# First version of a hand-synchronised DLRM tower: embedding gathers, pairwise dot products and a three-layer perceptron across all five engines

A Trainium2 kernel in raw Bass, reviewed for correctness before it was run.

## The reference

~~~python
import numpy as np
import jax
import jax.numpy as jnp
def _softmax(x, axis=-1):
    return jax.nn.softmax(x, axis=axis)
def _gelu(x):
    return jax.nn.gelu(x, approximate=True)
def _silu(x):
    return jax.nn.silu(x)
def _sigmoid(x):
    return jax.nn.sigmoid(x)
def _layernorm(x, axis=-1, eps=1e-05):
    m = jnp.mean(x, axis=axis, keepdims=True)
    v = jnp.var(x, axis=axis, keepdims=True)
    return (x - m) / jnp.sqrt(v + eps)
def _scatter_add(tgt, idx, src, axis=0):
    return tgt.at[idx].add(src)
def _segment_sum(src, seg, n):
    return jax.ops.segment_sum(src, seg, n)
kernel_name = 'mk_dlrm_tower_d1_rec_r8_db30f1'
def setup_inputs(seed: int=0):
    np.random.seed(seed)
    _w = jnp.asarray
    def _rec_inputs():
        import jax
        import jax.numpy as jnp
        _tk = jax.random.key(seed)
        dense_ctx = jax.random.normal(jax.random.fold_in(_tk, 190), (512, 16), jnp.float32)
        ids = jnp.stack([jax.random.randint(jax.random.fold_in(_tk, 200 + f), (512,), 0, v, jnp.int32) for f, v in enumerate([1000, 1250, 1000, 1000, 1000, 1000, 1000, 12500, 1250, 1250, 1000, 12500, 1250, 1000, 1000, 1250, 1250, 1000, 1250, 1250, 1000, 12500, 1000, 1000, 1250, 1000, 1000, 12500, 1000, 1250, 1000, 1000])], axis=1)
        tbl_0 = 0.05 * jax.random.normal(jax.random.fold_in(_tk, 500 + 0), (1000, 256), jnp.float32)
        tbl_1 = 0.05 * jax.random.normal(jax.random.fold_in(_tk, 500 + 1), (1250, 256), jnp.float32)
        tbl_2 = 0.05 * jax.random.normal(jax.random.fold_in(_tk, 500 + 2), (1000, 256), jnp.float32)
        tbl_3 = 0.05 * jax.random.normal(jax.random.fold_in(_tk, 500 + 3), (1000, 256), jnp.float32)
        tbl_4 = 0.05 * jax.random.normal(jax.random.fold_in(_tk, 500 + 4), (1000, 256), jnp.float32)
        tbl_5 = 0.05 * jax.random.normal(jax.random.fold_in(_tk, 500 + 5), (1000, 256), jnp.float32)
        tbl_6 = 0.05 * jax.random.normal(jax.random.fold_in(_tk, 500 + 6), (1000, 256), jnp.float32)
        tbl_7 = 0.05 * jax.random.normal(jax.random.fold_in(_tk, 500 + 7), (12500, 256), jnp.float32)
        tbl_8 = 0.05 * jax.random.normal(jax.random.fold_in(_tk, 500 + 8), (1250, 256), jnp.float32)
        tbl_9 = 0.05 * jax.random.normal(jax.random.fold_in(_tk, 500 + 9), (1250, 256), jnp.float32)
        tbl_10 = 0.05 * jax.random.normal(jax.random.fold_in(_tk, 500 + 10), (1000, 256), jnp.float32)
        tbl_11 = 0.05 * jax.random.normal(jax.random.fold_in(_tk, 500 + 11), (12500, 256), jnp.float32)
        tbl_12 = 0.05 * jax.random.normal(jax.random.fold_in(_tk, 500 + 12), (1250, 256), jnp.float32)
        tbl_13 = 0.05 * jax.random.normal(jax.random.fold_in(_tk, 500 + 13), (1000, 256), jnp.float32)
        tbl_14 = 0.05 * jax.random.normal(jax.random.fold_in(_tk, 500 + 14), (1000, 256), jnp.float32)
        tbl_15 = 0.05 * jax.random.normal(jax.random.fold_in(_tk, 500 + 15), (1250, 256), jnp.float32)
        tbl_16 = 0.05 * jax.random.normal(jax.random.fold_in(_tk, 500 + 16), (1250, 256), jnp.float32)
        tbl_17 = 0.05 * jax.random.normal(jax.random.fold_in(_tk, 500 + 17), (1000, 256), jnp.float32)
        tbl_18 = 0.05 * jax.random.normal(jax.random.fold_in(_tk, 500 + 18), (1250, 256), jnp.float32)
        tbl_19 = 0.05 * jax.random.normal(jax.random.fold_in(_tk, 500 + 19), (1250, 256), jnp.float32)
        tbl_20 = 0.05 * jax.random.normal(jax.random.fold_in(_tk, 500 + 20), (1000, 256), jnp.float32)
        tbl_21 = 0.05 * jax.random.normal(jax.random.fold_in(_tk, 500 + 21), (12500, 256), jnp.float32)
        tbl_22 = 0.05 * jax.random.normal(jax.random.fold_in(_tk, 500 + 22), (1000, 256), jnp.float32)
        tbl_23 = 0.05 * jax.random.normal(jax.random.fold_in(_tk, 500 + 23), (1000, 256), jnp.float32)
        tbl_24 = 0.05 * jax.random.normal(jax.random.fold_in(_tk, 500 + 24), (1250, 256), jnp.float32)
        tbl_25 = 0.05 * jax.random.normal(jax.random.fold_in(_tk, 500 + 25), (1000, 256), jnp.float32)
        tbl_26 = 0.05 * jax.random.normal(jax.random.fold_in(_tk, 500 + 26), (1000, 256), jnp.float32)
        tbl_27 = 0.05 * jax.random.normal(jax.random.fold_in(_tk, 500 + 27), (12500, 256), jnp.float32)
        tbl_28 = 0.05 * jax.random.normal(jax.random.fold_in(_tk, 500 + 28), (1000, 256), jnp.float32)
        tbl_29 = 0.05 * jax.random.normal(jax.random.fold_in(_tk, 500 + 29), (1250, 256), jnp.float32)
        tbl_30 = 0.05 * jax.random.normal(jax.random.fold_in(_tk, 500 + 30), (1000, 256), jnp.float32)
        tbl_31 = 0.05 * jax.random.normal(jax.random.fold_in(_tk, 500 + 31), (1000, 256), jnp.float32)
        _rk = jax.random.fold_in(_tk, 7)
        W_top1 = 0.0441942 * jax.random.normal(jax.random.fold_in(_tk, 801), (512, 512), jnp.float32)
        W_top2 = 0.0441942 * jax.random.normal(jax.random.fold_in(_tk, 802), (512, 256), jnp.float32)
        W_top3 = 0.0625 * jax.random.normal(jax.random.fold_in(_tk, 803), (256, 1), jnp.float32)
        b_top1 = jnp.zeros((512,), jnp.float32)
        b_top2 = jnp.zeros((256,), jnp.float32)
        return (dense_ctx, ids, tbl_0, tbl_1, tbl_2, tbl_3, tbl_4, tbl_5, tbl_6, tbl_7, tbl_8, tbl_9, tbl_10, tbl_11, tbl_12, tbl_13, tbl_14, tbl_15, tbl_16, tbl_17, tbl_18, tbl_19, tbl_20, tbl_21, tbl_22, tbl_23, tbl_24, tbl_25, tbl_26, tbl_27, tbl_28, tbl_29, tbl_30, tbl_31, W_top1, b_top1, W_top2, b_top2, W_top3)
    dense_ctx, ids, tbl_0, tbl_1, tbl_2, tbl_3, tbl_4, tbl_5, tbl_6, tbl_7, tbl_8, tbl_9, tbl_10, tbl_11, tbl_12, tbl_13, tbl_14, tbl_15, tbl_16, tbl_17, tbl_18, tbl_19, tbl_20, tbl_21, tbl_22, tbl_23, tbl_24, tbl_25, tbl_26, tbl_27, tbl_28, tbl_29, tbl_30, tbl_31, W_top1, b_top1, W_top2, b_top2, W_top3 = _rec_inputs()
    def _L0_rec_setup():
        import jax, jax.numpy as jnp
        import numpy as np
        B, N, D = (1024, 32, 256)
        key = jax.random.key(seed)
        x = jax.random.normal(key, (B, N, D), dtype=jnp.float32)
        return {'x': x}
    _L0_rec_all = _L0_rec_setup()
    _L0_rec_in = {k: v for k, v in _L0_rec_all.items() if k in ()}
    del _L0_rec_all
    return {'dense_ctx': dense_ctx, 'ids': ids, 'tbl_0': tbl_0, 'tbl_1': tbl_1, 'tbl_2': tbl_2, 'tbl_3': tbl_3, 'tbl_4': tbl_4, 'tbl_5': tbl_5, 'tbl_6': tbl_6, 'tbl_7': tbl_7, 'tbl_8': tbl_8, 'tbl_9': tbl_9, 'tbl_10': tbl_10, 'tbl_11': tbl_11, 'tbl_12': tbl_12, 'tbl_13': tbl_13, 'tbl_14': tbl_14, 'tbl_15': tbl_15, 'tbl_16': tbl_16, 'tbl_17': tbl_17, 'tbl_18': tbl_18, 'tbl_19': tbl_19, 'tbl_20': tbl_20, 'tbl_21': tbl_21, 'tbl_22': tbl_22, 'tbl_23': tbl_23, 'tbl_24': tbl_24, 'tbl_25': tbl_25, 'tbl_26': tbl_26, 'tbl_27': tbl_27, 'tbl_28': tbl_28, 'tbl_29': tbl_29, 'tbl_30': tbl_30, 'tbl_31': tbl_31, 'W_top1': W_top1, 'b_top1': b_top1, 'W_top2': W_top2, 'b_top2': b_top2, 'W_top3': W_top3}
def reference(dense_ctx, ids, tbl_0, tbl_1, tbl_2, tbl_3, tbl_4, tbl_5, tbl_6, tbl_7, tbl_8, tbl_9, tbl_10, tbl_11, tbl_12, tbl_13, tbl_14, tbl_15, tbl_16, tbl_17, tbl_18, tbl_19, tbl_20, tbl_21, tbl_22, tbl_23, tbl_24, tbl_25, tbl_26, tbl_27, tbl_28, tbl_29, tbl_30, tbl_31, W_top1, b_top1, W_top2, b_top2, W_top3):
    import jax
    import jax.numpy as jnp
    def _L0_rec_ref(x):
        import jax, jax.numpy as jnp
        import numpy as np
        B, N, D = (1024, 32, 256)
        b, n, d = x.shape
        iu, ju = jnp.triu_indices(n, k=1)
        dots = jnp.einsum('bnd,bmd->bnm', x, x)
        return dots[:, iu, ju]
    e = jnp.stack([tbl_0[ids[:, 0]], tbl_1[ids[:, 1]], tbl_2[ids[:, 2]], tbl_3[ids[:, 3]], tbl_4[ids[:, 4]], tbl_5[ids[:, 5]], tbl_6[ids[:, 6]], tbl_7[ids[:, 7]], tbl_8[ids[:, 8]], tbl_9[ids[:, 9]], tbl_10[ids[:, 10]], tbl_11[ids[:, 11]], tbl_12[ids[:, 12]], tbl_13[ids[:, 13]], tbl_14[ids[:, 14]], tbl_15[ids[:, 15]], tbl_16[ids[:, 16]], tbl_17[ids[:, 17]], tbl_18[ids[:, 18]], tbl_19[ids[:, 19]], tbl_20[ids[:, 20]], tbl_21[ids[:, 21]], tbl_22[ids[:, 22]], tbl_23[ids[:, 23]], tbl_24[ids[:, 24]], tbl_25[ids[:, 25]], tbl_26[ids[:, 26]], tbl_27[ids[:, 27]], tbl_28[ids[:, 28]], tbl_29[ids[:, 29]], tbl_30[ids[:, 30]], tbl_31[ids[:, 31]]], axis=1)
    z = _L0_rec_ref(e)
    z = z.reshape(z.shape[0], -1)
    h = jnp.concatenate([z, dense_ctx], axis=1)
    h = jnp.maximum(h @ W_top1 + b_top1, 0.0)
    h = jnp.maximum(h @ W_top2 + b_top2, 0.0)
    y = h @ W_top3
    return y
_drawn_inputs = setup_inputs
def setup_inputs(seed=0):
    import zlib
    import numpy as np
    out = dict(_drawn_inputs(seed))
    spreads = {'b_top1': (0.0, 0.1), 'b_top2': (0.0, 0.1)}
    factors = {}
    for name, (base, spread) in spreads.items():
        noise = np.random.default_rng([zlib.crc32(name.encode()), seed]).standard_normal(out[name].shape)
        drawn = base * np.exp(spread * noise) if base else spread * noise
        out[name] = jnp.asarray(drawn.astype(out[name].dtype))
    for name, factor in factors.items():
        out[name] = (out[name] * factor).astype(out[name].dtype)
    return out
~~~

## The kernel

A first version; none has passed the check yet.

The kernel gathers 32 embeddings per sample so that four samples fill the 128 partitions. It transposes them on the PE, forms each group's Gram matrix, and scatters the diagonal blocks into `dots`, laid out as the contraction operand of the first dense layer. The upper triangle is selected by zero weights in a rearranged `w1`, and the dense context takes the unused j=0 row. VectorE and ScalarE share the PSUM evacuation, and explicit semaphores pipeline eight quads in each of four batches while the next batch's gathers run ahead.

~~~python
import numpy as np
FIELDS = 32
DIM = 256
SAMPLES = 512
DENSE = 16
HIDDEN1 = 512
HIDDEN2 = 256
P = 128
SPG = P // FIELDS
BATCH = 128
BATCHES = SAMPLES // BATCH
GROUPS = BATCH // SPG
QUAD = 4
QUADS = GROUPS // QUAD
HALF = GROUPS // 2
CHUNKS = DIM // P
JO = FIELDS // SPG
M1 = HIDDEN1 // P
M2 = HIDDEN2 // P
def build_program(nc, tables, ids, limits, dense_t, w1_in, b1_in, w2_in, b2_in, w3_in, y_out):
    from contextlib import ExitStack
    import concourse.bass as bass
    import concourse.mybir as mybir
    fp32 = mybir.dt.float32
    int32 = mybir.dt.int32
    ALU = mybir.AluOpType
    ACT = mybir.ActivationFunctionType
    with ExitStack() as ctx:
        def sbuf(name, shape, dtype=fp32):
            return ctx.enter_context(nc.sbuf_tensor(name, shape, dtype))
        def psum(name, shape):
            return ctx.enter_context(nc.psum_tensor(name, shape, fp32))
        def sem(name):
            return ctx.enter_context(nc.semaphore(name))
        ids_sb = sbuf("ids_sb", [P, SAMPLES // SPG], int32)
        limits_sb = sbuf("limits_sb", [P, 2])
        rows = [sbuf(f"rows{h}", [P, HALF], int32) for h in range(2)]
        emb = sbuf("emb", [P, GROUPS, DIM])
        embT = sbuf("embT", [P, 2, CHUNKS, QUAD, P])
        dots = sbuf("dots", [P, JO, SAMPLES])
        ident = sbuf("ident", [P, P])
        w1 = sbuf("w1", [P, JO, HIDDEN1])
        w2 = sbuf("w2", [P, M1, HIDDEN2])
        w3 = sbuf("w3", [P, M2])
        b1 = sbuf("b1", [P, M1])
        b2 = sbuf("b2", [P, M2])
        h1T = sbuf("h1T", [P, M1, BATCH])
        h2T = sbuf("h2T", [P, M2, BATCH])
        y_sb = sbuf("y_sb", [1, SAMPLES])
        embT_ps = [[psum(f"embT_ps{r}{c}", [P, QUAD, P]) for c in range(CHUNKS)] for r in range(2)]
        gram_ps = [psum(f"gram_ps{r}", [P, QUAD, P]) for r in range(2)]
        mlp_ps = [psum(f"mlp_ps{r}", [P, QUAD, P]) for r in range(2)]
        h1_ps = [ps[:, 0, :] for ps in (*mlp_ps, *gram_ps)]
        h2_ps = [ps[:, 0, :] for ps in mlp_ps]
        y_ps = mlp_ps[0][0:1, 0, :]
        ids_here = sem("ids_here")
        limits_here = sem("limits_here")
        dense_here = sem("dense_here")
        w1_here = sem("w1_here")
        w2_here = sem("w2_here")
        small_here = [sem(n) for n in ("w3_here", "b1_here", "b2_here")]
        pad_zeroed = sem("pad_zeroed")
        ident_zeroed = sem("ident_zeroed")
        ident_ready = sem("ident_ready")
        rows_ready = sem("rows_ready")
        half_begun = sem("half_begun")
        emb_here = [sem(f"emb_here{n}") for n in range(QUADS)]
        transposed = sem("transposed")
        embT_dve = sem("embT_dve")
        embT_act = sem("embT_act")
        gram_done = sem("gram_done")
        dots_dve = sem("dots_dve")
        dots_act = sem("dots_act")
        h1_done = sem("h1_done")
        h1_ready = sem("h1_ready")
        h2_done = sem("h2_done")
        h2_ready = sem("h2_ready")
        y_done = sem("y_done")
        y_ready = sem("y_ready")
        stored = sem("stored")
        block = ctx.enter_context(nc.Block())
        ACT_S = (0,)
        DVE_S = (1, 2, 3)
        def spread(copy, k, n, s, q, *args):
            first = 1 if q == 0 else 0
            src = gram_ps[n % 2][FIELDS * s:FIELDS * (s + 1), :,
                                 FIELDS * s + JO * q + first:FIELDS * s + JO * (q + 1)]
            at = BATCH * k + GROUPS * s + QUAD * n
            dst = dots[FIELDS * q:FIELDS * (q + 1), first:JO, bass.ds(at, QUAD)]
            return copy(dst, src.rearrange("i g j -> i j g"), *args)
        @block.sync
        def _(sp):
            sp.dma_start(ids_sb[:, :], ids).then_inc(ids_here, 16)
            sp.dma_start(w1[:, :, :], w1_in).then_inc(w1_here, 16)
            sp.dma_start(w2[:, :, :], w2_in).then_inc(w2_here, 16)
            sp.wait_ge(pad_zeroed, 1)
            sp.dma_start(dots[0:DENSE, 0, :], dense_t).then_inc(dense_here, 16)
            sp.wait_ge(y_ready, BATCHES)
            sp.dma_start(y_out.rearrange("b a -> a b"), y_sb[:, :]).then_inc(stored, 16)
            sp.wait_ge(stored, 16)
        @block.gpsimd
        def _(pool):
            def gathers(k):
                for h in range(2):
                    pool.wait_ge(rows_ready, 2 * k + h + 1)
                    pool.sem_inc(half_begun, 1)
                    for g in range(HALF):
                        slot = h * HALF + g
                        pool.indirect_dma_start(
                            emb[:, slot, :], None, tables,
                            bass.IndirectOffsetOnAxis(rows[h][:, g:g + 1], 0),
                        ).then_inc(emb_here[slot // QUAD], 16)
            pool.wait_ge(ident_zeroed, 1)
            pool.affine_select(out=ident[:, :], in_=ident[:, :], compare_op=ALU.not_equal, fill=1.0,
                               base=0, pattern=[[-1, P]], channel_multiplier=1).then_inc(ident_ready, 1)
            with pool.Fori(0, BATCHES) as k:
                gathers(k)
        @block.scalar
        def _(act):
            act.dma_start(limits_sb[:, :], limits).then_inc(limits_here, 16)
            for s, dst, src in zip(small_here, (w3, b1, b2), (w3_in, b1_in, b2_in)):
                act.dma_start(dst[:, :], src).then_inc(s, 16)
            act.wait_ge(small_here[1], 16)
            act.wait_ge(small_here[2], 16)
            def take_embT(k, n):
                act.wait_ge(transposed, QUADS * k + n + 1)
                act.activation(embT[:, n % 2, 1, :, :], embT_ps[n % 2][1][:, :, :],
                               ACT.Copy).then_inc(embT_act, 1)
            def place_dots(k, n):
                act.wait_ge(gram_done, QUADS * k + n + 1)
                for s in ACT_S:
                    for q in range(SPG):
                        last = spread(act.activation, k, n, s, q, ACT.Copy)
                last.then_inc(dots_act, 1)
            def batch(k):
                take_embT(k, 0)
                for n in range(QUADS):
                    if n + 1 < QUADS:
                        take_embT(k, n + 1)
                    place_dots(k, n)
                for m in range(M1):
                    act.wait_ge(h1_done, M1 * k + m + 1)
                    act.activation(h1T[:, m, :], h1_ps[m], ACT.Relu,
                                   bias=b1[:, m:m + 1]).then_inc(h1_ready, 1)
                for m in range(M2):
                    act.wait_ge(h2_done, M2 * k + m + 1)
                    act.activation(h2T[:, m, :], h2_ps[m], ACT.Relu,
                                   bias=b2[:, m:m + 1]).then_inc(h2_ready, 1)
            with act.Fori(0, BATCHES) as k:
                batch(k)
        @block.vector
        def _(dve):
            dve.memset(ident[:, :], 0.0).then_inc(ident_zeroed, 1)
            dve.memset(dots[0:FIELDS, 0, :], 0.0).then_inc(pad_zeroed, 1)
            dve.wait_ge(ids_here, 16)
            dve.wait_ge(limits_here, 16)
            def stage_rows(k, h):
                dve.tensor_scalar(rows[h][:, :], ids_sb[:, bass.ds(GROUPS * k + HALF * h, HALF)],
                                  limits_sb[:, 0:1], limits_sb[:, 1:2],
                                  ALU.min, ALU.add).then_inc(rows_ready, 1)
            def take_embT(k, n):
                dve.wait_ge(transposed, QUADS * k + n + 1)
                dve.tensor_copy(embT[:, n % 2, 0, :, :], embT_ps[n % 2][0][:, :, :]).then_inc(embT_dve, 1)
            def place_dots(k, n):
                dve.wait_ge(gram_done, QUADS * k + n + 1)
                for s in DVE_S:
                    for q in range(SPG):
                        last = spread(dve.tensor_copy, k, n, s, q)
                last.then_inc(dots_dve, 1)
            def batch(k, more):
                take_embT(k, 0)
                for n in range(QUADS):
                    if n + 1 < QUADS:
                        take_embT(k, n + 1)
                    if more and n + 1 == HALF // QUAD:
                        stage_rows(k + 1, 0)
                    if more and n + 1 == QUADS - 1:
                        stage_rows(k + 1, 1)
                    place_dots(k, n)
                dve.wait_ge(y_done, k + 1)
                dve.tensor_copy(y_sb[0:1, bass.ds(BATCH * k, BATCH)], y_ps).then_inc(y_ready, 1)
            stage_rows(0, 0)
            stage_rows(0, 1)
            with dve.Fori(0, BATCHES - 1) as k:
                batch(k, more=True)
            batch(BATCHES - 1, more=False)
        @block.tensor
        def _(pe):
            def transposes(k, n):
                pe.wait_ge(emb_here[n], 16 * QUAD * (k + 1))
                if n >= 2:
                    pe.wait_ge(embT_dve, QUADS * k + n - 1)
                    pe.wait_ge(embT_act, QUADS * k + n - 1)
                for c in range(CHUNKS):
                    for g in range(QUAD):
                        last = pe.transpose(embT_ps[n % 2][c][:, g, :],
                                            emb[:, QUAD * n + g, P * c:P * (c + 1)], ident[:, :])
                last.then_inc(transposed, 1)
            def gram(k, n):
                pe.wait_ge(embT_dve, QUADS * k + n + 1)
                pe.wait_ge(embT_act, QUADS * k + n + 1)
                if n >= 2:
                    pe.wait_ge(dots_dve, QUADS * k + n - 1)
                    pe.wait_ge(dots_act, QUADS * k + n - 1)
                for g in range(QUAD):
                    for c in range(CHUNKS):
                        e = embT[:, n % 2, c, g, :]
                        last = pe.matmul(gram_ps[n % 2][:, g, :], e, e,
                                         start=(c == 0), stop=(c == CHUNKS - 1))
                last.then_inc(gram_done, 1)
            def perceptron(k):
                pe.wait_ge(dots_dve, QUADS * (k + 1))
                pe.wait_ge(dots_act, QUADS * (k + 1))
                pe.wait_ge(y_ready, k)
                for m in range(M1):
                    for j in range(JO):
                        last = pe.matmul(h1_ps[m], w1[:, j, P * m:P * (m + 1)],
                                         dots[:, j, bass.ds(BATCH * k, BATCH)],
                                         start=(j == 0), stop=(j == JO - 1))
                    last.then_inc(h1_done, 1)
                for m in range(M2):
                    for c in range(M1):
                        if m == 0:
                            pe.wait_ge(h1_ready, M1 * k + c + 1)
                        last = pe.matmul(h2_ps[m], w2[:, c, P * m:P * (m + 1)], h1T[:, c, :],
                                         start=(c == 0), stop=(c == M1 - 1))
                    last.then_inc(h2_done, 1)
                for c in range(M2):
                    pe.wait_ge(h2_ready, M2 * k + c + 1)
                    last = pe.matmul(y_ps, w3[:, c:c + 1], h2T[:, c, :],
                                     start=(c == 0), stop=(c == M2 - 1))
                last.then_inc(y_done, 1)
            def batch(k):
                transposes(k, 0)
                for n in range(QUADS):
                    if n + 1 < QUADS:
                        transposes(k, n + 1)
                    gram(k, n)
                perceptron(k)
            pe.wait_ge(ident_ready, 1)
            pe.wait_ge(w1_here, 16)
            pe.wait_ge(w2_here, 16)
            pe.wait_ge(small_here[0], 16)
            pe.wait_ge(dense_here, 16)
            with pe.Fori(0, BATCHES) as k:
                batch(k)
def kernel(**inputs):
    import concourse.bacc as bacc
    from concourse import mybir
    from concourse.bass_utils import run_bass_kernel_spmd
    a = {name: np.asarray(value) for name, value in inputs.items()}
    tables = [a[f"tbl_{f}"] for f in range(FIELDS)]
    heights = np.array([t.shape[0] for t in tables])
    limits = np.stack([np.tile(heights - 1, SPG), np.tile(np.cumsum(heights) - heights, SPG)], axis=1)
    ids = a["ids"].reshape(BATCHES, SPG, GROUPS, FIELDS).transpose(1, 3, 0, 2).reshape(P, SAMPLES // SPG)
    w1 = np.zeros((SPG, FIELDS, JO, HIDDEN1), a["W_top1"].dtype)
    first, second = np.triu_indices(FIELDS, 1)
    w1[second // JO, first, second % JO] = a["W_top1"][:len(first)]
    w1[0, :DENSE, 0] = a["W_top1"][len(first):]
    def by_partition(x):
        return x.reshape(-1, P, x.shape[-1]).transpose(1, 0, 2)
    arrays = {
        "tables": np.concatenate(tables, axis=0),
        "ids": ids,
        "limits": limits.astype(np.float32),
        "dense_t": a["dense_ctx"].T,
        "w1": w1.reshape(P, JO, HIDDEN1),
        "b1": a["b_top1"].reshape(M1, P).T,
        "w2": by_partition(a["W_top2"]),
        "b2": a["b_top2"].reshape(M2, P).T,
        "w3": a["W_top3"].reshape(M2, P).T,
    }
    arrays = {name: np.ascontiguousarray(x) for name, x in arrays.items()}
    nc = bacc.Bacc("TRN2", target_bir_lowering=False, num_devices=1)
    t = {name: nc.dram_tensor(f"in_{name}", x.shape, mybir.dt.from_np(x.dtype), kind="ExternalInput").ap()
         for name, x in arrays.items()}
    y = nc.dram_tensor("y", (SAMPLES, 1), mybir.dt.float32, kind="ExternalOutput").ap()
    build_program(nc, t["tables"], t["ids"], t["limits"], t["dense_t"], t["w1"], t["b1"], t["w2"],
                  t["b2"], t["w3"], y)
    r = run_bass_kernel_spmd(nc, [{f"in_{name}": x for name, x in arrays.items()}], core_ids=[0])
    return r.results[0]["y"]
~~~

## The check

The check is the build for the chip, then a run in the instruction-level simulator with its race detector on. The run must end, and the outputs must be finite and agree with the reference within bounds. The ways it can end:

A. it passes
B. a data race: two accesses to the same memory (SBUF, PSUM or DRAM) that nothing orders, a PSUM bank conflict among them
C. a semaphore race: a wait that different increments can meet, or an increment or clear that is not ordered with a wait and can change what the wait sees
D. deadlock or hang: instructions wait on each other for ever, whether the build finds the cycle, the simulator stops, or the run times out
E. NaN or inf turns up in an output or on the way
F. wrong values: finite, but they differ from the reference by more than the check allows
G. a read of memory that was never written or still holds another tile's data, or an access out of bounds
H. the build refuses the kernel: no space, an operand or instruction that the hardware rules do not allow, or a check of the builder such as low-precision accumulation
I. the chip stops the program with an error

## The review, before the run

**`rows` and `emb` reuse (gather against staging).** Pool waits for `rows_ready` at `2 * k + h + 1`. DVE stages two halves before its loop and two in each of three trips, which makes 8, and Pool's last wait is 2·3+1+1 = 8.
- Half 0 is restaged at n=3, after `take_embT(k, 4)`. That waits for `transposed` ≥ 8k+5, so PE has passed `emb_here[0..4]` ≥ 64(k+1) and finished reading slots 0–15.
- Half 1 is restaged at n=6, after `take_embT(k, 7)`, so all eight quads have landed and been transposed.
- Offsets and slots are therefore both free, and no gather of batch k+1 can add to an `emb_here[n]` still awaited for batch k.
- Each `emb_here[n]` receives four DMAs × 16 = 64 per batch, and the wait requires all of it. `half_begun` is incremented but never awaited, which is harmless.

**`embT` and its PSUM.** PE order is T0 T1 G0 T2 G1 T3 and so on, so T(n) follows G(n-2). `transposed` ≥ 8k+n+1 therefore frees `embT[:, n % 2]`. `embT_ps` is guarded for n≥2 by both evacuation counts at 8k+n-1. For n=0,1 of the next batch, G6 and G7 have already waited for 8k+7 and 8k+8.

**`gram_ps`.** For n≥2, `gram` waits for both dots counts at 8k+n-1. `perceptron` waits for 8(k+1) before `h1_ps[2]` and `h1_ps[3]` reuse these banks. The m=0 pass of layer two waits for h1_ready up to 4k+4 before the next batch writes them.

**`mlp_ps`.** h2[0] follows h1_ready 4k+1, and h2[1] follows all four. y follows h2_ready, and the next h1 follows `pe.wait_ge(y_ready, k)`. No bank has a reader and a PE writer at once.

**ACT and DVE on one bank.** This place deserves the least trust. Both read `gram_ps[n % 2]` at the same time, ACT on partitions 0–31 (`ACT_S = (0,)`) and DVE on 32–127. The Trainium skill's PSUM page says different quadrants of one bank may be accessed together, so this is legal unless the detector works by whole banks. Their `dots` writes interleave at columns 128k+32s+4n..+3 and are disjoint element by element. Only a detector that uses bounding ranges would object.

**Accumulation flags.** Each g finishes c=0,1 before the next `start` clears the bank's bits. No two groups are open in one bank.

**Completion by the last instruction.** Increments ride on the last matmul or copy of a run. The skill's tensor page supports PE completing in order, and ACT and DVE are FIFO. DVE and ACT never consume their own results.

**Deadlock.** E0, E1, D0, E2, D1 on DVE and ACT matches PE's order. G2 needs D0, which needs only G0. The batch tail runs h1, h2, y with matching counts of 4, 2 and 1. SP's `wait_ge(y_ready, BATCHES)` is met by four copies. No cycle appears.

**Layout.** Partition 32s+f and column 32k+slot hold sample 128k+32s+slot, and `at` writes the same number. Row 32q+i, index j holds pair (i, 8q+j), matching `w1[second // JO, first, second % JO]`. Pairs number 496, and the 16 dense rows sit at q=0, j=0. `first` = 1 for q=0 protects that row.

**Initialisation.** The pad memset covers partitions 0–31 at j=0, and the dense DMA waits for `pad_zeroed`. PE waits for `dense_here`. Every other element of a batch's `dots` is written before the h1 matmuls read it.

**Numerics and space.** Row numbers pass through fp32 below 2^24, so they are exact. All matrix work is fp32. PSUM is exactly eight 2 KiB banks, and SBUF use is under 100 KiB per partition.

**Build.** Partition starts are multiples of 32, access patterns have three dimensions, and fp32 transposes write fp32. Many register-valued slices and waits inside `Fori` remain a small risk.

Chances: A 78%, B 7%, C 3%, D 2%, E 1%, F 2%, G 1%, H 5%, I 1%.

Forecast: A

## The result

The version passed the check.

## Why

The version passed, so the build, the simulator run, the race detector and the comparison all accepted it. No run with a part left out is shown. The orderings below are read from the code, and the slips named are "not run".

**Gathers against their readers.** `emb` has one buffer, and its reuse is gated through DVE.
- DVE calls `stage_rows(k + 1, 0)` at n=3, after `take_embT(k, 4)` has waited for `transposed` ≥ 8k+5. Quads 0–4 have then landed and been transposed, so slots 0–15 and `rows[0]` are free.
- `stage_rows(k + 1, 1)` comes at n=6, after quad 7.
- Staging one quad earlier, before `take_embT(k, 4)`, would prove only quads 0–3 done. That still suffices for half 0; a further quad earlier would not.

**Gather semaphores.** Four gathers add 64 to each `emb_here[n]`, and PE waits for `16 * QUAD * (k + 1)`, the full total. The Trainium skill's page on DMA says an intermediate value does not show which bytes have landed, so a wait for 16 or 48 would leave slots unproved. The gate above also keeps the next batch from adding to a count still awaited.

**PSUM reuse.** For n≥2, `gram` waits for `dots_dve` and `dots_act` at 8k+n-1, which covers quad n-2 in the same bank. The counts are separate, so one engine running ahead cannot stand in for the other. One shared semaphore with a summed threshold could have been met that way, though in this code the waits on `embT_dve` and `embT_act` at 8k+n+1 also come after each engine's copies of quad n-2 in program order.

The perceptron waits for 8(k+1) on both before layer one enters `gram_ps`. In `mlp_ps[0]`, h1, h2, y and the next batch's h1 are separated by `h1_ready`, `h2_ready` and `pe.wait_ge(y_ready, k)`. That last wait repeats an order the code already gives: DVE copies y before its `dots` copies of the next batch, and the next perceptron waits for those on `dots_dve`.

**ACT and DVE in one bank.** `ACT_S = (0,)` reads partitions 0–31, and `DVE_S = (1, 2, 3)` reads 32–127. The skill's PSUM page reports different quadrants of one bank running clean. Splitting the work by j or g instead would put both engines in one quadrant.

**`dots` and the weights.** Partition 32q+i at index j holds pair (i, 8q+j), as `w1[second // JO, first, second % JO]` expects. Pairs outside the upper triangle meet zero weights but are still read, so they must be finite.

The row j=0, q=0 holds no pair, so dense context uses partitions 0–15. The memset clears partitions 0–31, of which 16–31 keep the zeros, and `sp.wait_ge(pad_zeroed, 1)` puts the dense load after it. `first = 1 if q == 0 else 0` keeps the copies off that row. Without the memset, partitions 16–31 would have been unwritten when the layer-one matmuls read them.

**Trips.** DVE runs three trips with `more=True` and a final batch with `more=False`. Rows are staged 2+6=8 times, equal to Pool's last wait of 8. A fourth staging trip would slice `ids_sb` from column 128, past its 128 columns.

**What is not settled.** A pass does not show which orderings were close in time or how large the error margin was. `half_begun` has no waiter, so the run says nothing about its purpose.

## On a chip

The simulator pass leaves open whether, on a chip, the increment on the last of several ScalarE or VectorE copies also proves that the earlier copies' writes have landed; the Trainium skill's tensor page states in-order completion for matmuls, and nothing shown states it as plainly for these copies. The shared `gram_ps` bank rests on firmer ground, because the PSUM page reports different quadrants measured clean on trn2. No chip run of this kernel is shown.

## The review in hindsight

The forecast of A was right. The deciding step was working out the gather loop in numbers: `take_embT(k, 4)` proves quads 0–4, and `take_embT(k, 7)` proves all eight. With the staging count of 8 against Pool's last wait of 8, this closed the single-buffered `emb` and `rows` and kept each `emb_here[n]` unambiguous.

The second useful step was choosing the ACT and DVE reads of one `gram_ps` bank as the least trusted place and settling the reads by quadrant and the `dots` writes by column. The 7% on B matched the only question left there, how coarsely the detector compares accesses.

One step was thinner than it read. Under "Completion by the last instruction", the review put ACT and DVE beside PE with "ACT and DVE are FIFO". FIFO issue is weaker than in-order completion of writes, which the tensor page states for matmuls only. The pass shows that the simulator accepts it.

## What to carry to other kernels

When one buffer is refilled by asynchronous gathers, find the event that permits the refill and count which reads it proves finished, for each part of the buffer. Where several DMAs share a semaphore, check that the wait asks for their full sum and that no later round can add to it early. Where two engines read one PSUM bank and nothing orders the reads, check that the split follows the 32-partition quadrants. Where zero weights mask unused rows, check that those rows are written with finite values.
